# A change to a kernel

A Trainium2 kernel in raw Bass. Each change is traced through the code before it is run; then its result is given, and at the end why.

## The inputs

From the reference program:

~~~python
kernel_name = 'mk_vit_tower_d1_tok_img256_r4_bb9d0c'
~~~

The reference program's inputs, by name, type and shape:

~~~text
x: float32 [32, 64, 75, 3]
L0_tok_A: float32 [75, 75]
L0_tok_W0: float32 [3, 128]
L0_tok_b0: float32 [128]
L0_tok_g0: float32 [128]
L0_tok_be0: float32 [128]
L0_tok_m0: float32 [128]
L0_tok_v0: float32 [128]
L0_tok_W1: float32 [128, 128]
L0_tok_b1: float32 [128]
L0_tok_g1: float32 [128]
L0_tok_be1: float32 [128]
L0_tok_m1: float32 [128]
L0_tok_v1: float32 [128]
L0_tok_W2: float32 [128, 64]
L0_tok_b2: float32 [64]
L0_tok_g2: float32 [64]
L0_tok_be2: float32 [64]
L0_tok_m2: float32 [64]
L0_tok_v2: float32 [64]
L0_attn_ln1_w: float32 [64]
L0_attn_ln1_b: float32 [64]
L0_attn_in_proj_w: float32 [128, 64]
L0_attn_conv_w: float32 [64, 1, 3]
L0_attn_conv_b: float32 [64]
L0_attn_ssm_B: float32 [64, 8]
L0_attn_ssm_C: float32 [64, 8]
L0_attn_ssm_D: float32 [64]
L0_attn_out_proj_w: float32 [64, 64]
L0_attn_ln2_w: float32 [64]
L0_attn_ln2_b: float32 [64]
L0_attn_fc1_w: float32 [256, 64]
L0_attn_fc1_b: float32 [256]
L0_attn_fc2_w: float32 [64, 256]
L0_attn_fc2_b: float32 [64]
L0_ffn_ln1_w: float32 [64]
L0_ffn_ln2_w: float32 [64]
L0_ffn_wq: float32 [64, 64]
L0_ffn_wk: float32 [32, 64]
L0_ffn_wv: float32 [32, 64]
L0_ffn_wo: float32 [64, 64]
L0_ffn_router_w: float32 [8, 64]
L0_ffn_w1: float32 [8, 170, 64]
L0_ffn_w2: float32 [8, 64, 170]
L0_ffn_w3: float32 [8, 170, 64]
~~~

## The kernel

This version passes the check below. Parts that the changes do not touch are left out, as marked.

~~~python
from contextlib import ExitStack
import numpy as np
import concourse.bass as bass
from concourse import mybir
F32 = mybir.dt.float32
F32R = mybir.dt.float32r
BF16 = mybir.dt.bfloat16
ALU = mybir.AluOpType
ACT = mybir.ActivationFunctionType
AX = mybir.AxisListType
P = 128
SEQS, T, V, CIN, C1, C = 32, 64, 75, 3, 128, 64
# ... lines 13 to 15 left out
SF = 12
NSTEP = -(-FRAMES // SF)
SUMS = NSTEP * SF
STEPS = 8
GF = STEPS * SF
GTILES = -(-NSTEP // STEPS)
LOOP = NSTEP // STEPS - 4
REST = NSTEP - LOOP * STEPS
HALF = SF // 2 * V
TRIO = 3 * V
BR = TRIO // 2 + 1
BLOCKS = 2 * SF // 3
PRODUCTS = [(0, 0), (0, 1), (0, 2), (1, 0), (1, 1), (2, 0)]
XR = len(PRODUCTS) * CIN + 3
# ... lines 30 to 42 left out
WARM_START = 4
WARM = (16, 16, 20)
LAG = 3
WEIGH_LAG = LAG + 4
def offsets(parts):
    at, out = 0, {}
    for name, n in parts:
# ... lines 50 to 56 stand in the diff
              ("bd_wo", P), ("wq", P), ("wk", P), ("wv", 2 * NKV * HD), ("router", NE),
              ("fc2_b", C), ("ln1_w", 1), ("ln1_b", 1), ("conv_w", 3), ("conv_b", 1), ("ssm_b", 8),
              ("ssm_c", 8), ("ssm_d", 1), ("ln2_w", 1), ("ln2_b", 1), ("fc1_b", FFB), ("rms1_w", 1),
              ("rms2_w", 1), ("tri", P), ("causal", T), ("rope", P), ("fold", P),
              ("head", NH), ("expert", TILES * NE)]
MOE_PARTS = [("w1", NHID), ("w3", NHID), ("w2", NHB * 2 * C)]
def block_of_hidden(b):
    first, last = b * P, min((b + 1) * P, NHID) - 1
    return last - first + 1, first // HID, last // HID - first // HID + 1
GCN_AT, GCN_N = offsets(GCN_PARTS)
TAIL_AT, TAIL_N = offsets(TAIL_PARTS)
MOE_AT, MOE_N = offsets(MOE_PARTS)
def program(nc, x, gcn, tail, moe, out):
    ctx = ExitStack()
    with ctx:
        def sb(name, shape, dt=F32):
            return ctx.enter_context(nc.sbuf_tensor(name, shape, dt))
        def sem(name):
            return ctx.enter_context(nc.semaphore(name))
# ... lines 76 to 78 left out
        def g(name, rows=P):
            at, n = GCN_AT[name]
            return gcn_sb[0:rows, at:at + n]
        def w(name, r0=0, r1=P):
            at, n = TAIL_AT[name]
            return tail_sb[r0:r1, at:at + n]
# ... lines 85 to 87 left out
        x_tile = sb("x_tile", [V, CIN * GF])
        gx_parts = sb("gx_parts", [GF, 3, CIN, V], BF16)
        gx_rest = sb("gx_rest", [GF, CIN * V])
        gx_rows = nc.dram_tensor("gx_rows", (3, CIN, GF, V), BF16).ap()
        buf_s = sb("buf_s", [P, 2, NH * T])
        buf_p = sb("buf_p", [P, 2, NH * T])
        buf_t = sb("buf_t", [P, CHUNK * NE * C])
        buf_ch = sb("buf_ch", [P, 4, PAIRS * P])
        buf_ff = sb("buf_ff", [P, FFB, PAIRS * P])
        buf_g = sb("buf_g", [P, GF * V // 2])
        gxr = buf_g[0:GROUP, :].bitcast(BF16).rearrange("p (b n) -> p b n", b=2)
        buf_r = sb("buf_r", [P, 8 * HALF], F32R)
# ... lines 100 to 110 stand in the diff
        w1g_l = sb("w1g_l", [P, C1], F32R)
        mean_a = sb("mean_a", [P, V])
        c0 = sb("c0", [XR, C1])
        w0s = sb("w0s", [XR, C1])
        c1 = sb("c1", [P, 1])
        c2 = sb("c2", [P, 2, C])
# ... lines 117 to 124 stand in the diff
        x_new = sb("x_new", [P, TILES, C])
        n_tok = sb("n_tok", [P, TILES, C])
        d_tok = sb("d_tok", [P, TILES, C])
        y_tok = sb("y_tok", [P, TILES, C])
        q_tok = y_tok
        row_a = sb("row_a", [P, TILES])
        row_s = sb("row_s", [P, TILES])
# ... lines 132 to 142 left out
        at = NHB * CT + TILES * 2 * C
        kb = [t.rearrange("p (k q h s) -> p k q h s", k=GT, q=2, h=NH)
              for t in (buf_g[:, 0:n_kb], buf_1[:, at:at + n_kb])]
        vb = buf_1[:, 0:TILES * 4 * 2 * VW]
        n_twice = buf_1[:, NHB * CT:NHB * CT + TILES * 2 * C].rearrange("p (j a c) -> p j a c", j=TILES, a=2)
# ... lines 148 to 165 left out
        hh = buf_1[:, 0:NHB * CT].rearrange("p (b n) -> p b n", b=NHB)
        eo = buf_t
        ps = ctx.enter_context(nc.psum_tensor("ps", [P, 8, 512], F32))
        gcn_loaded, tail_loaded, moe_loaded = sem("gcn_loaded"), sem("tail_loaded"), sem("moe_loaded")
        gcn_rest_loaded, x_loaded = sem("gcn_rest_loaded"), sem("x_loaded")
        gx_summed, gx_part0, gx_left, gx_part1, gx_part2 = (
            sem("gx_summed"), sem("gx_part0"), sem("gx_left"), sem("gx_part1"), sem("gx_part2"))
        ones_ready, rows_stored = sem("ones_ready"), sem("rows_stored")
# ... lines 174 to 187 stand in the diff
            sem("pad_zero"), sem("xz_summed"), sem("xc_copied"), sem("conv_ready"), sem("xc_silu"),
            sem("z_silu"))
        xc_turned, xc_tok_ready, cum_summed, yz_ready, mix_summed, h_new_ready = (
            sem("xc_turned"), sem("xc_tok_ready"), sem("cum_summed"), sem("yz_ready"),
            sem("mix_summed"), sem("h_new_ready"))
        fc1_summed, gelu_ready, fc2_summed = sem("fc1_summed"), sem("gelu_ready"), sem("fc2_summed")
        q_summed, q_ready, k_summed, k_ready, v_summed, v_ready = (
            sem("q_summed"), sem("q_ready"), sem("k_summed"), sem("k_ready"), sem("v_summed"),
            sem("v_ready"))
        vb_zero, vb_ones = sem("vb_zero"), sem("vb_ones")
        kf_summed, kb_ready, s_summed, s_masked, s_shifted, exp_ready, pt_turned, pt_ready = (
            sem("kf_summed"), sem("kb_ready"), sem("s_summed"), sem("s_masked"), sem("s_shifted"),
            sem("exp_ready"), sem("pt_turned"), sem("pt_ready"))
        pv_summed, y_ready, y_turned, y_ch, wo_summed, x4_ready, resid_ready = (
            sem("pv_summed"), sem("y_ready"), sem("y_turned"), sem("y_ch"), sem("wo_summed"),
            sem("x4_ready"), sem("resid_ready"))
        f_turned, f_high, f_ready, wh_ready, wl_ready = (
            sem("f_turned"), sem("f_high"), sem("f_ready"), sem("wh_ready"), sem("wl_ready"))
        lg_summed, lg_ready, lexp_ready = sem("lg_summed"), sem("lg_ready"), sem("lexp_ready")
        e1_summed, e3_summed, silu_ready, hh_ready, eo_summed, eo_free, out_ready, stored = (
            sem("e1_summed"), sem("e3_summed"), sem("silu_ready"), sem("hh_ready"),
            sem("eo_summed"), sem("eo_free"), sem("out_ready"), sem("stored"))
        chunk_summed = sem("chunk_summed")
        dve_chain = sem("dve_chain")
        h1_ps = ps[0:BR, 0:2, :]
        g_ps = ps[:, 2:4, 0:HALF]
        h2_ps = ps[:, 4:6, 0:HALF]
        gx_ps = ps[0:GF, 7, 0:CIN * V]
        def split(ap, a):
            return ap.rearrange("p (a b) -> p a b", a=a)
# ... lines 218 to 220 left out
        def _(sp):
            first = GCN_AT[FIRST][0]
            sp.dma_start(gcn_sb[:, 0:first], gcn[:, 0:first]).then_inc(gcn_loaded, 16)
            sp.dma_start(x_tile[:], x[0:V, :]).then_inc(x_loaded, 16)
            sp.dma_start(gcn_sb[:, first:], gcn[:, first:]).then_inc(gcn_rest_loaded, 16)
            for j in range(GTILES):
# ... lines 227 to 234 left out
                if j + 1 < GTILES:
                    sp.wait_ge(gx_summed, j + 1)
                    sp.dma_start(x_tile[:], x[(j + 1) * V:(j + 2) * V, :]).then_inc(x_loaded, 16)
                sp.wait_ge(rows_stored, 16 * (j + 1))
                for half in range(2):
                    if (2 * j + half) * STEPS // 2 >= NSTEP:
                        continue
                    if j:
                        sp.wait_ge(h1_summed, 2 * (STEPS * (j - 1) + STEPS // 2 * (half + 1)))
                    row = 0
                    for part in range(3):
                        n = 3 - part
                        sp.dma_start(gxr[row:row + n * CIN, half, :],
                                     gx_rows[part:part + 1, :, half * GF // 2:(half + 1) * GF // 2, :]
                                     .rearrange("p c f v -> p c (f v)").to_broadcast([n, CIN, GF // 2 * V])
# ... lines 250 to 261 left out
        def _(pe):
            def gx_sums(j):
                pe.wait_ge(x_loaded, 16 * (j + 1))
                for c in range(CIN):
                    mm = pe.matmul(gx_ps[:, c * V:(c + 1) * V], x_tile[:, c * GF:(c + 1) * GF], g("at", V),
                                   start=True, stop=True)
                mm.then_inc(gx_summed, 1)
            def layer0(s):
                half, k = divmod(s % STEPS, STEPS // 2)
                for b in range(BLOCKS):
# ... lines 272 to 274 left out
                    if b % (BLOCKS // 2) == BLOCKS // 2 - 1:
                        mm.then_inc(h1_summed, 1)
# ... lines 277 to 285 left out
            def layer1(par):
# ... lines 287 to 291 left out
                mm.then_inc(h2_summed, 1)
            pe.wait_ge(gcn_loaded, 16)
            gx_sums(0)
            pe.wait_ge(gcn_rest_loaded, 16)
            pe.matmul(ps[:, 0, 0:V], g("mean_v", V), g("a", V), start=True, stop=True).then_inc(mean_summed, 1)
            for _ in range(WARM_START):
                pe.matmul(ps[:, 6, :], g("w0"), g("bn0")[:, 0:512], start=True, stop=True)
            pe.wait_ge(w0_ready, 1)
            pe.wait_ge(mean_ready, 1)
            pe.wait_ge(rows_loaded[0], LOADS)
            layer0(0)
            pe.wait_ge(h1_ready[0], 1)
            pe.wait_ge(h1_ready[1], 1)
            mix(0)
            layer0(1)
            pe.wait_ge(w1g_low, 1)
            def tile(i, steps):
                at = i * STEPS
                for s in range(steps or STEPS):
                    if not steps or s + 1 < steps:
                        pe.wait_ge(h1_ready[0], at + s + 2)
                        pe.wait_ge(h1_ready[1], at + s + 2)
                    if not steps or s + 2 < steps:
                        if (s + 2) % (STEPS // 2) == 0:
                            j, half = divmod((s + 2) // (STEPS // 2), 2)
                            pe.wait_ge(rows_loaded[half], LOADS * (i + j + 1))
                        layer0(s + 2)
                    pe.wait_ge(g_ready, 2 * (at + s + 1))
                    if not steps or s + 1 < steps:
                        mix((s + 1) % 2)
                    pe.wait_ge(h2_ready, at + s + 1)
                    layer1(s % 2)
                    if s % STEPS == 0 and not (steps and s + STEPS > steps):
                        pe.wait_ge(gx_part2, i + s // STEPS + 1)
                        if s == 3 * STEPS:
                            pe.wait_ge(h_new_ready, 1)
                        gx_sums(i + s // STEPS + 1)
                    if steps:
                        beside(s)
# ... lines 331 to 339 left out
            def last_layer(d, first, tiles):
                for k in tiles:
                    j = HT * d + k
                    bank, at = divmod(k, HT // 2)
                    mm = pe.matmul(ps[:, first + bank, at * 2 * C:(at + 1) * 2 * C], sums[:, j * P:(j + 1) * P],
                                   w2s[:].rearrange("p a c -> p (a c)"), start=True, stop=True)
# ... lines 346 to 402 left out
            def make_values(d):
                if d:
                    pe.wait_ge(s_masked, HT)
                for p in range(HP):
                    for q in range(2):
                        at = HC * d + p * P + q * T
                        for a in range(2):
                            mm = pe.matmul(ps[a * T:(a + 1) * T, 2, (2 * p + q) * C:(2 * p + q + 1) * C],
# ... lines 411 to 419 stand in the diff
                    turn_norm(0, 0)
                if s == 8:
                    mixer_xc(0)
                if s == 9:
                    mixer_z(0)
                if s == 11:
                    turn_xc(0)
                if s == 12:
                    pe.wait_ge(gx_part2, LOOP + 3)
# ... lines 429 to 433 left out
                if s == 19:
                    pe.wait_ge(gx_part2, LOOP + 4)
# ... lines 436 to 458 left out
            with pe.Fori(0, LOOP) as i:
                tile(i, 0)
            tile(LOOP, REST)
            def stay_warm(bank, n):
                for _ in range(n):
                    pe.matmul(ps[:, bank, :], w1g_h[:], w1_h[:, 0:512], start=True, stop=True)
            pe.wait_ge(h2w_free, 2 + (TILES - 1) * P // SF)
# ... lines 466 to 468 left out
            pe.wait_ge(h2w_free, 2 + NSTEP)
            last_layer(1, 0, range(HT - 1, HT))
            pe.wait_ge(kb_ready, 1)
            pe.wait_ge(h2_ready, NSTEP + 1)
# ... lines 473 to 576 left out
            def up(k, step, cols):
                b = step % NHB
                rows = block_of_hidden(b)[0]
                for bank, hi, lo, done, free in ((0, w1_h, w1_l, e1_summed, silu_ready),
# ... lines 581 to 584 left out
                    part = slice(b * P, b * P + rows)
                    pe.matmul(o, hi[:, part], f_r[:, cols], start=True, stop=False)
                    pe.matmul(o, lo[:, part], f_r[:, cols], start=False, stop=True).then_inc(done, 1)
# ... lines 588 to 634 left out
            with pe.Fori(1, TILES // (2 * CHUNK) - 1) as i:
# ... lines 636 to 638 left out
        def _(act):
            def gx_copy(j):
                act.wait_ge(gx_summed, j + 1)
                act.activation(gx_parts[:, 0, :, :].rearrange("f c v -> f (c v)"), gx_ps,
                               ACT.Copy).then_inc(gx_part0, 1)
            def g_copy(k, par):
                for v in range(2):
                    act.wait_ge(g_summed, 2 * k + v + 1)
                    act.activation(gh[:, par, v * HALF:(v + 1) * HALF], g_ps[:, v, :], ACT.Copy).then_inc(g_high, 1)
            def h1_relu(k, par):
                act.wait_ge(h1_summed, 2 * k + 1)
                act.activation(h1[:, par, 0:BLOCKS // 2, :].rearrange("v k c -> v (k c)"), h1_ps[:, 0, :],
                               ACT.Relu).then_inc(h1_ready[0], 1)
            def h1_relu_rest(k, par):
# ... lines 653 to 663 stand in the diff
                act.wait_ge(inverse_ready, guesses[0])
# ... lines 665 to 688 stand in the diff
            def half(d):
                return slice(HC * d, HC * (d + 1))
            def norm_scale(n, d, scale, bias=None):
                act.wait_ge(norm_turned, n + 3 * d + 1)
                if bias is None:
                    act.activation(n_ch[:, half(d)], ps[:, 6, :], ACT.Copy, scale=scale).then_inc(norm_ch, 1)
                else:
                    act.activation(n_ch[:, half(d)], ps[:, 6, :], ACT.Identity, bias=bias,
                                   scale=scale).then_inc(norm_ch, 1)
            def row_guess(d, norms=1):
                rsqrt_guess(row_t[:, 0, 0:norms, HT * d:HT * (d + 1)])
            def copy_xc(d):
                act.wait_ge(xz_summed, 2 * d + 1)
                act.activation(xc_pad[:, HT * d:HT * (d + 1), 2:T + 2],
                               ps[:, 6, :].rearrange("p (q t) -> p q t", t=T), ACT.Copy).then_inc(xc_copied, 1)
# ... lines 704 to 709 left out
            def copy_xc_tok(d):
                act.wait_ge(xc_turned, d + 1)
                act.activation(xc_tok[:, HP * d:HP * (d + 1), :].rearrange("p a b -> p (a b)"), ps[:, 6, :],
                               ACT.Copy).then_inc(xc_tok_ready, 1)
            def gelu(d, fb):
                act.wait_ge(fc1_summed, FFB * d + fb + 1)
                act.activation(ff[:, fb, half(d)], ps[:, 7 - fb % 2, :], ACT.Gelu,
                               bias=w("fc1_b")[:, fb:fb + 1]).then_inc(gelu_ready, 1)
            def key_blocks(n, bank):
# ... lines 719 to 721 left out
                for h in range(NH):
                    a = act.activation(kb[n % 2][:, :, :, h, :].rearrange("p k q s -> p (k q) s"),
                                       split(ps[:, bank, :], 2 * GT), ACT.Copy, scale=w("head")[:, h:h + 1])
                a.then_inc(kb_ready, 1)
            def beside(s):
                if s == 0:
                    act.wait_ge(moe_loaded, 16)
                    act.activation(w1_h[:], m("w1"), ACT.Copy).then_inc(wh_ready, 1)
                if s == 1:
                    act.activation(w3_h[:], m("w3"), ACT.Copy).then_inc(wh_ready, 1)
# ... lines 732 to 762 left out
            with act.Fori(0, LOOP) as i:
                tile(i, 0)
            tile(LOOP, REST)
            beside(REST - 1)
            spread = vb.rearrange("p (n e v) -> p n e v", e=2, v=VW)
            def copy_values(d):
                act.wait_ge(vb_ones, 2)
                act.wait_ge(v_summed, d + 1)
                for a in range(2):
                    rows = slice(a * T, (a + 1) * T)
                    n = HP * 2 * 2 * NKV
                    act.activation(spread[rows, n * d:n * (d + 1), a, 0:HD],
                                   ps[rows, 2, :].rearrange("p (n v) -> p n v", v=HD),
                                   ACT.Copy).then_inc(v_ready, 1)
            def y_copy(d):
                act.wait_ge(y_turned, d + 1)
                act.activation(n_ch[:, half(d)], ps[:, 7, :], ACT.Copy).then_inc(y_ch, 1)
            def attend(d, k):
                a = HT * d + k
                if k < HT:
# ... lines 783 to 785 left out
                    act.activation(pr[:, a % 2, :], sm[:, a % 2, :], ACT.Exp, scale=HD ** -0.5).then_inc(exp_ready, 1)
                if k >= 2:
# ... lines 788 to 790 left out
                    act.activation(pt[:, a % 2, :], ps[:, 4 + a % 2, 0:2 * P], ACT.Copy).then_inc(pt_ready, 1)
# ... lines 792 to 820 left out
            def tokens_high(n):
                act.wait_ge(f_turned, n + 1)
                act.activation(f_r[:, n * GT * P:(n + 1) * GT * P], ps[:, 6, :], ACT.Copy,
                               scale=w("rms2_w")).then_inc(f_high, 1)
# ... lines 825 to 857 left out
                        if ahead == 11:
                            router_exp(1)
            two_chunks(0, False, True)
            with act.Fori(1, TILES // (2 * CHUNK) - 1) as i:
                two_chunks(i, False)
            two_chunks(TILES // (2 * CHUNK) - 1, True)
        @block.gpsimd
# ... lines 865 to 884 stand in the diff
            pool.wait_ge(vb_zero, 1)
            for a in range(2):
                pool.memset(spread[a * T:(a + 1) * T, :, a, HD:VW], 1.0).then_inc(vb_ones, 1)
            pool.wait_ge(vb_ones, 2)
            for n, (hi, lo, name) in enumerate(((w1_h, w1_l, "w1"), (w3_h, w3_l, "w3"))):
                pool.wait_ge(wh_ready, n + 1)
                pool.tensor_tensor(lo[:], m(name), hi[:].bitcast(F32), ALU.subtract).then_inc(wl_ready, 1)
            for d in range(2):
                tiles = slice(HT * d, HT * (d + 1))
                pool.wait_ge(x4_ready, d + 1)
                pool.tensor_tensor(h_tok[:, tiles, :], x_new[:, tiles, :], h_new[:, tiles, :],
                                   ALU.add).then_inc(resid_ready, 1)
        @block.vector
        def _(dve):
            chain = [0]
            def link(ins):
                chain[0] += 1
                ins.then_inc(dve_chain, 1)
                dve.wait_ge(dve_chain, chain[0])
            def bcast(ap, n):
                return ap.rearrange("p (a o) -> p a o", o=1).to_broadcast([ap.shape[0], ap.shape[1], n])
            def gx_left_parts(j):
                dve.wait_ge(gx_part0, j + 1)
                part = [gx_parts[:, n, :, :].rearrange("f c v -> f (c v)") for n in range(3)]
                dve.tensor_tensor(gx_rest[:], gx_ps, part[0], ALU.subtract).then_inc(gx_left, 1)
                dve.wait_ge(gx_left, j + 1)
                dve.tensor_copy(part[1], gx_rest[:]).then_inc(gx_part1, 1)
                dve.wait_ge(gx_part1, j + 1)
                dve.tensor_tensor(part[2], gx_rest[:], part[1], ALU.subtract).then_inc(gx_part2, 1)
            dve.wait_ge(gcn_loaded, 16)
# ... lines 915 to 921 stand in the diff
                if invert:
                    dve.reciprocal(t[:, 0, :], e).then_inc(inverse_ready, 1)
                dve.wait_ge(guess_ready, guesses[0])
                link(dve.tensor_tensor(t[:, 1, :], t[:, 0, :], t[:, 0, :], ALU.mult))
                link(dve.scalar_tensor_tensor(out=t[:, 1, :], in0=t[:, 1, :], scalar=-0.5, in1=e,
                                              op0=ALU.mult, op1=ALU.mult))
                link(dve.scalar_tensor_tensor(out=t[:, 1, :], in0=t[:, 1, :], scalar=1.5, in1=t[:, 0, :],
                                              op0=ALU.add, op1=ALU.mult))
# ... lines 930 to 936 stand in the diff
                link(dve.tensor_tensor(c, c, s, ALU.mult))
                return dve.tensor_tensor(c, c, bn[:, 4 * n:5 * n], ALU.add)
            link(bn_shift(s0, c0[:], bn0, C1))
            link(dve.tensor_tensor(w0s[:], g("w0", XR), s0, ALU.mult))
            link(dve.scalar_tensor_tensor(out=w0s[:], in0=c0[:], scalar=g("bias_row", XR), in1=w0s[:],
                                          op0=ALU.mult, op1=ALU.add))
            part = g("part", XR)
            left = w0s[:]
            for n in range(2):
                link(dve.tensor_copy(w0_p[:, n, :], left))
                link(dve.tensor_tensor(w0_t[:, n, :], left, w0_p[:, n, :], ALU.subtract))
                left = w0_t[:, n, :]
            link(dve.tensor_scalar(left, left, part[:, 2:3], None, ALU.mult))
            link(dve.scalar_tensor_tensor(out=left, in0=w0_p[:, 1, :], scalar=part[:, 1:2], in1=left,
                                          op0=ALU.mult, op1=ALU.add))
            dve.scalar_tensor_tensor(out=w0_b[:], in0=w0_p[:, 0, :], scalar=part[:, 0:1], in1=left,
# ... lines 953 to 962 stand in the diff
                    cols = slice(v * HALF, (v + 1) * HALF)
# ... lines 964 to 997 stand in the diff
                        beside(s)
            def tiles(t, d):
                return t[:, HT * d:HT * (d + 1), :]
            def tile_cols(t, d):
                return tiles(t, d).rearrange("p j c -> p (j c)")
            def half(t, d):
                return t[:, HC * d:HC * (d + 1)]
            def row(ap):
                return ap.rearrange("p (a c) -> p a c", a=1).to_broadcast([P, HT, C])
            def mean_square(src, d, eps, then=None):
                rows = slice(HT * d, HT * (d + 1))
                link(dve.tensor_tensor(tiles(q_tok, d), src, src, ALU.mult))
                link(dve.tensor_reduce(row_s[:, rows], tiles(q_tok, d), AX.X, ALU.add))
                if then is not None:
                    dve.tensor_scalar(row_v[:, 1, rows], row_s[:, rows], (1.0 + then) / C, eps * then,
                                      ALU.mult, ALU.add)
                link(dve.tensor_scalar(row_v[:, 0, rows], row_s[:, rows], 1.0 / C, eps, ALU.mult, ALU.add))
# ... lines 1015 to 1020 left out
            def times_row(src, dst, d, norm=0):
                return dve.tensor_tensor(dst, src, bcast(row_t[:, 1, norm, HT * d:HT * (d + 1)], C), ALU.mult)
            def centre(src, d):
                mean = row_a[:, HT * d:HT * (d + 1)]
                link(dve.tensor_reduce(mean, src, AX.X, ALU.add))
                link(dve.tensor_scalar(mean, mean, -1.0 / C, None, ALU.mult))
                link(dve.tensor_tensor(tiles(d_tok, d), src, bcast(mean, C), ALU.add))
            def h_tokens(d, first):
                both = ps[:, first:first + 2, :].rearrange("p b (j a c) -> p (b j) a c", a=2, c=C)
                dve.wait_ge(h_summed, d + 1)
                link(dve.tensor_tensor(tiles(d_tok, d), both[:, :, 1, :], row(c2[:, 1, :]), ALU.add))
            def h_residual(d, first):
                both = ps[:, first:first + 2, :].rearrange("p b (j a c) -> p (b j) a c", a=2, c=C)
                link(dve.tensor_tensor(tiles(h_tok, d), both[:, :, 0, :], row(c2_b[:]), ALU.add))
# ... lines 1035 to 1043 left out
            def convolve(d):
# ... lines 1045 to 1047 left out
                link(dve.tensor_scalar(cv, pad[:, :, 2:T + 2], cw[:, 2:3], w("conv_b"), ALU.mult, ALU.add))
                link(dve.scalar_tensor_tensor(out=c2nd, in0=pad[:, :, 1:T + 1], scalar=cw[:, 1:2], in1=cv,
                                              op0=ALU.mult, op1=ALU.add))
                dve.scalar_tensor_tensor(out=cv, in0=pad[:, :, 0:T], scalar=cw[:, 0:1], in1=c2nd,
                                         op0=ALU.mult, op1=ALU.add).then_inc(conv_ready, 1)
            def skip(d):
                dve.wait_ge(xc_silu, d + 1)
                link(dve.tensor_scalar(half(cv_ch, d), half(xc_ch, d), w("ssm_d"), None, ALU.mult))
            def gate_y(d):
                dve.wait_ge(cum_summed, d + 1)
                link(dve.scalar_tensor_tensor(out=half(cv_ch, d), in0=ps[:, 7, :], scalar=bcs[:, 0:1],
                                              in1=half(cv_ch, d), op0=ALU.mult, op1=ALU.add))
                dve.wait_ge(z_silu, d + 1)
                dve.tensor_tensor(half(cw_ch, d), half(cv_ch, d), half(z_ch, d), ALU.mult).then_inc(yz_ready, 1)
            def add_mixer(d):
                dve.wait_ge(mix_summed, d + 1)
                link(dve.tensor_tensor(tile_cols(x_new, d), tile_cols(x_tok, d), ps[:, 6, :], ALU.add))
                centre(tiles(x_new, d), d)
            def add_x(d):
                link(dve.tensor_tensor(tiles(h_tok, d), tiles(h_tok, d), tiles(x_new, d), ALU.add))
            def add_mlp(d):
                dve.wait_ge(fc2_summed, d + 1)
                dve.tensor_tensor(tile_cols(h_new, d), tile_cols(h_tok, d), ps[:, 7, :],
                                  ALU.add).then_inc(h_new_ready, 1)
                dve.wait_ge(h_new_ready, d + 1)
                centre(tiles(h_new, d), d)
            rope = w("rope").rearrange("p (a t) -> p a t", a=1).to_broadcast([P, HP, P])
            def rotate(d, par, keys, bank):
                o, summed, ready = (kk, k_summed, k_ready) if keys else (qq, q_summed, q_ready)
                dve.wait_ge(summed, 2 * d + par + 1)
                dve.tensor_tensor(split(o[:, par, HC * d:HC * (d + 1)], HP), split(ps[:, bank, :], HP), rope,
                                  ALU.mult).then_inc(ready, 1)
            def beside(s):
                if s in (7, 16, 24):
                    gx_left_parts(LOOP + 1 + -(-s // STEPS))
                if s == 0:
                    link(bn_shift(s2, c2[:, 0, :], bn2, C))
                    link(dve.tensor_tensor(w2s[:, 0, :], g("w2"), s2, ALU.mult))
                    for n, t in enumerate((w2s, c2)):
                        link(dve.tensor_reduce(w2m[:, n:n + 1], t[:, 0, :], AX.X, ALU.add))
                        link(dve.scalar_tensor_tensor(out=t[:, 1, :], in0=w2m[:, n:n + 1].to_broadcast([P, C]), scalar=-1.0 / C,
# ... lines 1089 to 1098 stand in the diff
                    measure(0, 1e-5, 1e-5)
                if s == 4:
                    normalise(0, 2)
                if s == 5:
                    layer_norm_x(0)
                if s == 8:
                    convolve(0)
                if s == 9:
                    skip(0)
                if s == 11:
                    gate_y(0)
                if s == 13:
                    add_mixer(0)
                if s == 14:
                    measure(0, 1e-5)
                if s == 15:
                    normalise(0)
                if s == 17:
                    add_x(0)
                if s == 21:
                    add_mlp(0)
                if s == 22:
                    measure(0, 1e-5, 1e-6)
                if s == 23:
                    normalise(0, 2)
                if s == 24:
                    layer_norm_x(0)
                if 26 <= s < 30:
                    rotate(0, (s - 26) // 2, s % 2, 6 + s % 2)
            with dve.Fori(0, LOOP) as i:
                tile(i, 0)
            tile(LOOP, REST)
            causal = w("causal").rearrange("p (a s) -> p a s", a=1).to_broadcast([P, NH, T])
            def shift(a):
                s = split(sm[:, a % 2, :], NH)
                dve.wait_ge(s_summed, a + 1)
                if a >= 2:
                    dve.wait_ge(exp_ready, a - 1)
                dve.tensor_tensor(s, split(ps[:, 2 + a % 2, 0:NH * T], NH), causal, ALU.add).then_inc(s_masked, 1)
                dve.wait_ge(s_masked, a + 1)
                link(dve.tensor_reduce(mx[:, a % 2, :], s, AX.X, ALU.max))
                dve.tensor_tensor(s, s, bcast(mx[:, a % 2, :], T), ALU.subtract).then_inc(s_shifted, 1)
            def divide(n):
# ... lines 1142 to 1146 left out
                dve.tensor_tensor(y_tok[:, HT * d + par:HT * (d + 1):2, :].rearrange("p k (h v) -> p k h v", h=NH),
                                  o[:, :, :, 0:HD], r.to_broadcast([P, GT, NH, HD]), ALU.mult).then_inc(y_ready, 1)
            def add_attention(d):
                dve.wait_ge(wo_summed, d + 1)
                dve.tensor_tensor(tile_cols(x_new, d), tile_cols(x_tok, d), ps[:, 7, :], ALU.add).then_inc(x4_ready, 1)
                dve.wait_ge(x4_ready, d + 1)
                mean_square(tiles(x_new, d), d, 1e-6)
            def scale_twice(d, invert=True):
                row_rsqrt(d, 1, invert)
                dve.tensor_tensor(n_twice[:, HT * d:HT * (d + 1), :, :],
                                  tiles(x_new, d).rearrange("p j (a c) -> p j a c", a=1).to_broadcast([P, HT, 2, C]),
                                  row_t[:, 1, 0, HT * d:HT * (d + 1)].rearrange("p (j a c) -> p j a c", a=1, c=1)
                                  .to_broadcast([P, HT, 2, C]), ALU.mult).then_inc(norm_ready, 1)
# ... lines 1160 to 1188 left out
            def hidden(k, step):
# ... lines 1190 to 1193 left out
                dve.tensor_tensor(hh[0:rows, b, :], act_h[0:rows, step % 2, :], ps[0:rows, 2 + step % 2, 0:CT],
                                  ALU.mult).then_inc(hh_ready, 1)
            def tokens_low(n):
                cols = slice(n * GT * P, (n + 1) * GT * P)
                dve.wait_ge(f_high, n + 1)
                dve.scalar_tensor_tensor(out=f_r[C:, cols], in0=ps[C:, 6, :], scalar=w("rms2_w", C, P),
                                         in1=f_r[C:, cols].bitcast(F32), op0=ALU.mult,
                                         op1=ALU.subtract).then_inc(f_ready, 1)
            all_expert = w("expert").rearrange("p (j e) -> p j e", e=NE)
            def router_logits(d):
# ... lines 1204 to 1209 left out
                dve.tensor_tensor(l, l, bcast(largest, NE), ALU.subtract).then_inc(lg_ready, 1)
# ... lines 1211 to 1260 left out
            dve.nop().then_inc(eo_free, 4)
# ... lines 1262 to 1274 left out
            def weigh(i, c, piece, last):
                n = i * 2 + c
                at = n * CHUNK
                t = piece % CHUNK
                if piece < CHUNK:
                    one = slice(at + t, at + t + 1) if last else bass.ds(at + t, 1)
                    if t == 0:
                        dve.wait_ge(eo_summed, n + 1)
                    dve.tensor_tensor(eo[:, t * NE * C:(t + 1) * NE * C].rearrange("p (t e c) -> p t e c", t=1, e=NE),
                                      ps[:, 4 + CHUNK * c + t:5 + CHUNK * c + t, :].rearrange("p t (e c) -> p t e c", e=NE),
                                      gate[:, one, :].rearrange("p t (e c) -> p t e c", c=1)
                                      .to_broadcast([P, 1, NE, C]), ALU.mult).then_inc(eo_free, 1)
                else:
                    dve.wait_ge(eo_free, 4 + 2 * n + t + 1)
                    dve.tensor_reduce(n_tok[:, CHUNK * c + t:CHUNK * c + t + 1, :],
                                      eo[:, t * NE * C:(t + 1) * NE * C].rearrange("p (t e c) -> p t c e", t=1, e=NE),
                                      AX.X, ALU.add).then_inc(chunk_summed, 1)
                    if t == CHUNK - 1:
                        two = slice(at, at + CHUNK) if last else bass.ds(at, CHUNK)
                        dve.wait_ge(chunk_summed, CHUNK * (n + 1))
                        dve.tensor_tensor(y_tok[:, two, :], n_tok[:, CHUNK * c:CHUNK * (c + 1), :], h_tok[:, two, :],
                                          ALU.add).then_inc(out_ready, 1)
            def two_chunks(i, last, first=False):
                for step in range(2 * NHB):
# ... lines 1299 to 1302 left out
                    if 0 <= piece < 2 * CHUNK and c >= 0:
                        weigh(i, c, piece, last)
# ... lines 1305 to 1318 left out
            with dve.Fori(1, TILES // (2 * CHUNK) - 1) as i:
                two_chunks(i, False)
            two_chunks(TILES // (2 * CHUNK) - 1, True)
def layout(inputs):
    f = {k: np.asarray(v) for k, v in inputs.items()}
    tok = lambda n: f["L0_tok_" + n]
    at = lambda n: f["L0_attn_" + n]
    fn = lambda n: f["L0_ffn_" + n]
    bn = lambda i, rows: np.concatenate([np.broadcast_to(tok(f"{n}{i}"), (rows, tok(f"{n}{i}").shape[0]))
# ... lines 1328 to 1334 left out
    w0 = np.zeros((XR, C1), np.float32)
    w0[:XR - 3] = np.tile(tok("W0"), (len(PRODUCTS), 1))
    takes = np.concatenate([np.repeat([part for _, part in PRODUCTS], CIN), np.arange(3)])
    mix = np.zeros((BR, 2, 2 * V), np.float32)
    for b in range(2):
        for r in range(b, BR):
            frame, v = divmod(b * (BR - 1) + r, V)
            mix[r, b, (frame - b) * V:(frame - b + 1) * V] = tok("A")[:, v]
# ... lines 1343 to 1348 stand in the diff
        "mix": mix, "ident": np.eye(P, dtype=np.float32), "mean_v": np.full((V, P), 1.0 / V, np.float32),
    }, GCN_AT, GCN_N)
    x = np.zeros((GTILES * GF, V, CIN), np.float32)
    x[:FRAMES] = f["x"].reshape(FRAMES, V, CIN)
    x = x.reshape(GTILES, GF, V, CIN).transpose(0, 2, 3, 1).reshape(GTILES * V, CIN * GF)
    def diag2(a):
        out = np.zeros((2 * a.shape[0], 2 * a.shape[1]), np.float32)
# ... lines 1356 to 1374 left out
    tail = pack({
# ... lines 1376 to 1382 left out
        "fc2_b": np.broadcast_to(at("fc2_b"), (P, C)),
# ... lines 1384 to 1401 left out
    moe = pack({
        "w1": up(fn("w1")), "w3": up(fn("w3")),
# ... lines 1404 to 1416 left out
~~~

## The check

Each version is built for the chip and then run in the instruction-level simulator with its race detector on. The run must end, and the outputs must be finite and agree with the reference within bounds. A version can fail by a data race, a semaphore race, a deadlock, NaN or inf, wrong values, a read of memory that it has not written, or a refusal by the build. The simulator fills memory that was never written with NaN and refuses most reads of bytes that still belong to an earlier tile.

## Change 1, to the kernel above

~~~diff
--- before.py
+++ after.py
@@ -50,7 +50,7 @@
         out[name] = (at, n)
         at += n
     return out, at
-GCN_PARTS = [("at", V), ("w0", C1), ("bn0", 5 * C1), ("bn1", 5), ("bn2", 5 * C), ("bias_row", 1), ("part", 3),
+GCN_PARTS = [("at", V), ("w0", C1), ("bn0", 5 * C1), ("bn1", 5), ("bn2", 5 * C), ("bn1_row", 2 * C1), ("bias_row", 1), ("part", 3),
              ("a", V), ("mean_v", P), ("mix", 2 * 2 * V), ("w1", C1), ("w2", C), ("ident", P)]
 FIRST = "a"
 TAIL_PARTS = [("bd_xc", P), ("bd_z", P), ("bd_out", P), ("bd_fc1", FFB * P), ("bd_fc2", FFB * P),
@@ -100,11 +100,11 @@
         buf_1 = sb("buf_1", [P, 2 * BLOCKS * C1 + 8 * HALF + SUMS])
         w0_b = sb("w0_b", [XR, C1], BF16)
         w0_p = sb("w0_p", [XR, 2, C1], BF16)
-        w0_t = sb("w0_t", [XR, 2, C1])
         at = 2 * BLOCKS * C1
         h1 = buf_1[0:BR, 0:at].rearrange("v (b k c) -> v b k c", b=2, c=C1)
-        h2, h2w = (buf_1[:, at + n * 4 * HALF:at + (n + 1) * 4 * HALF].rearrange("p (b n) -> p b n", b=2)
-                   for n in range(2))
+        h2w = buf_1[:, at + 4 * HALF:at + 8 * HALF].rearrange("p (b n) -> p b n", b=2)
+        w1s, lift = buf_1[:, at:at + C1], buf_1[:, at + C1:at + C1 + P]
+        w0_t = buf_1[0:XR, at + C1 + P:at + 3 * C1 + P].rearrange("p (n c) -> p n c", n=2)
         sums = buf_1[:, at + 8 * HALF:at + 8 * HALF + SUMS]
         gh, gl = (buf_r[:, n * 4 * HALF:(n + 1) * 4 * HALF].rearrange("p (b n) -> p b n", b=2) for n in range(2))
         w1g_h = sb("w1g_h", [P, C1], F32R)
@@ -117,8 +117,10 @@
         c2_b = sb("c2_b", [P, C])
         w2s = sb("w2s", [P, 2, C])
         w2m = sb("w2m", [P, 2])
-        bn_e = sb("bn_e", [P, C1 + 1 + C])
-        bn_t = sb("bn_t", [P, 2, C1 + 1 + C])
+        bn_e = sb("bn_e", [P, C1 + 1 + C + C1])
+        bn_t = sb("bn_t", [P, 2, C1 + 1 + C + C1])
+        floor_1 = sb("floor_1", [P, 1])
+        mean_sum = sb("mean_sum", [P, 1])
         h_tok = sb("h_tok", [P, TILES, C])
         h_new = sb("h_new", [P, TILES, C])
         x_tok = sb("x_tok", [P, TILES, C])
@@ -174,14 +176,15 @@
         rows_loaded = [sem("rows_loaded_a"), sem("rows_loaded_b")]
         mean_summed, mean_ready = sem("mean_summed"), sem("mean_ready")
         inverse_ready, guess_ready = sem("inverse_ready"), sem("guess_ready")
-        w0_ready, w1g_high, w1g_low, bn1_ready, w2_ready = (
-            sem("w0_ready"), sem("w1g_high"), sem("w1g_low"), sem("bn1_ready"), sem("w2_ready"))
+        w0_ready, w1g_high, w1g_low, w2_ready = (
+            sem("w0_ready"), sem("w1g_high"), sem("w1g_low"), sem("w2_ready"))
         g_high = sem("g_high")
         h1_summed = sem("h1_summed")
         h1_ready = [sem("h1_ready_a"), sem("h1_ready_b")]
         g_summed, g_ready = sem("g_summed"), sem("g_ready")
         h2_summed, h2_ready = sem("h2_summed"), sem("h2_ready")
-        h2_free, h2w_free = sem("h2_free"), sem("h2w_free")
+        h2w_free = sem("h2w_free")
+        w1_scaled, lift_summed, lift_added = sem("w1_scaled"), sem("lift_summed"), sem("lift_added")
         h_summed = sem("h_summed")
         norm_ready, norm_turned, norm_ch = sem("norm_ready"), sem("norm_turned"), sem("norm_ch")
         pad_zero, xz_summed, xc_copied, conv_ready, xc_silu, z_silu = (
@@ -411,9 +414,13 @@
                                            n_ch[:, at:at + T], w("wv"), start=True, stop=True)
                 mm.then_inc(v_summed, 1)
             def beside(s):
+                if s == 2:
+                    pe.wait_ge(w2_ready, 1)
+                    pe.matmul(ps[:, 6, 0:2 * C], lift, w2s[:].rearrange("p a c -> p (a c)"),
+                              start=True, stop=True).then_inc(lift_summed, 1)
                 if s == 3:
                     pe.wait_ge(tail_loaded, 16)
-                    pe.wait_ge(w2_ready, 1)
+                    pe.wait_ge(lift_added, 1)
                     pe.wait_ge(gx_part2, LOOP + 2)
                     last_layer(0, 6, range(HT))
                 if s == 7:
@@ -653,11 +660,6 @@
                 act.wait_ge(h1_summed, 2 * k + 2)
                 act.activation(h1[:, par, BLOCKS // 2:, :].rearrange("v k c -> v (k c)"), h1_ps[:, 1, :],
                                ACT.Relu).then_inc(h1_ready[1], 1)
-            def h2_relu(k, par):
-                act.wait_ge(h2_summed, k + 1)
-                act.wait_ge(h2_free, k + 1)
-                act.activation(split(h2[:, par, :], 2), h2_ps, ACT.Relu, bias=c1[:, 0:1],
-                               scale=bn_t[:, 1, C1:C1 + 1]).then_inc(h2_ready, 1)
             guesses = [0]
             def rsqrt_guess(t):
                 guesses[0] += 1
@@ -665,24 +667,23 @@
                 act.activation(t, t, ACT.Sqrt).then_inc(guess_ready, 1)
             gx_copy(0)
             rsqrt_guess(bn_t[:, 0, :])
-            act.wait_ge(gcn_rest_loaded, 16)
-            act.activation(w1g_h[:], g("w1"), ACT.Copy).then_inc(w1g_high, 1)
             h1_relu(0, 0)
+            h1_relu_rest(0, 0)
+            act.wait_ge(w1_scaled, 1)
+            act.activation(w1g_h[:], w1s, ACT.Copy).then_inc(w1g_high, 1)
             g_copy(0, 0)
             h1_relu(1, 1)
-            act.wait_ge(bn1_ready, 1)
+            h1_relu_rest(1, 1)
             def tile(i, steps):
                 at = i * STEPS
                 for s in range(steps or STEPS):
                     if not steps or s + 2 < steps:
                         h1_relu(at + s + 2, s % 2)
-                        if steps and s + 2 >= 4:
-                            h1_relu_rest(at + s + 2, s % 2)
+                        h1_relu_rest(at + s + 2, s % 2)
                     if not steps or s + 1 < steps:
                         g_copy(at + s + 1, (s + 1) % 2)
                     if steps and s:
                         beside(s - 1)
-                    h2_relu(at + s, s % 2)
                     if s % STEPS == 0 and not (steps and s + STEPS > steps):
                         act.wait_ge(rows_stored, 16 * (i + s // STEPS + 1))
                         gx_copy(i + s // STEPS + 1)
@@ -865,20 +866,6 @@
         def _(pool):
             pool.memset(gxr, 1.0).then_inc(ones_ready, 1)
             pool.memset(xc_pad[:, :, 0:2], 0.0).then_inc(pad_zero, 1)
-            def tile(i, steps):
-                for s in range(steps):
-                    k = i * STEPS + s
-                    pool.wait_ge(h2_ready, k + 2)
-                    pool.wait_ge(h2w_free, k + 1)
-                    pool.tensor_tensor(split(h2w[:, s % 2, :], SF), split(h2[:, s % 2, :], SF),
-                                       mean_a[:].rearrange("p (a v) -> p a v", a=1).to_broadcast([P, SF, V]),
-                                       ALU.mult).then_inc(h2_free, 1)
-            pool.wait_ge(mean_ready, 1)
-            pool.nop().then_inc(h2_free, 2)
-            pool.nop().then_inc(h2_ready, 1)
-            with pool.Fori(0, LOOP) as i:
-                tile(i, STEPS)
-            tile(LOOP, REST - 1)
             spread = vb.rearrange("p (n e v) -> p n e v", e=2, v=VW)
             pool.wait_ge(h_summed, 2)
             pool.memset(vb, 0.0).then_inc(vb_zero, 1)
@@ -915,7 +902,8 @@
             bn0, bn1, bn2 = g("bn0", XR), g("bn1"), g("bn2")
             dve.tensor_scalar(bn_e[:, 0:C1], g("bn0")[:, C1:2 * C1], 1e-5, None, ALU.add)
             dve.tensor_scalar(bn_e[:, C1:C1 + 1], bn1[:, 1:2], 1e-5, None, ALU.add)
-            link(dve.tensor_scalar(bn_e[:, C1 + 1:], bn2[:, C:2 * C], 1e-5, None, ALU.add))
+            dve.tensor_scalar(bn_e[:, C1 + 1 + C:], g("bn1_row")[:, C1:2 * C1], 1e-5, None, ALU.add)
+            link(dve.tensor_scalar(bn_e[:, C1 + 1:C1 + 1 + C], bn2[:, C:2 * C], 1e-5, None, ALU.add))
             guesses = [0]
             def rsqrt(e, t, invert=True):
                 guesses[0] += 1
@@ -930,7 +918,8 @@
             dve.reciprocal(bn_t[:, 0, :], bn_e[:]).then_inc(inverse_ready, 1)
             gx_left_parts(0)
             rsqrt(bn_e[:], bn_t, False)
-            s0, s1, s2 = bn_t[0:XR, 1, 0:C1], bn_t[:, 1, C1:C1 + 1], bn_t[:, 1, C1 + 1:]
+            s0, s1, s2 = bn_t[0:XR, 1, 0:C1], bn_t[:, 1, C1:C1 + 1], bn_t[:, 1, C1 + 1:C1 + 1 + C]
+            s1_row = bn_t[:, 1, C1 + 1 + C:]
             def bn_shift(s, c, bn, n):
                 link(dve.tensor_tensor(s, s, bn[:, 0:n], ALU.mult))
                 link(dve.tensor_tensor(c, bn[:, 2 * n:3 * n], bn[:, 3 * n:4 * n], ALU.subtract))
@@ -953,10 +942,18 @@
                                      op0=ALU.mult, op1=ALU.add).then_inc(w0_ready, 1)
             dve.wait_ge(mean_summed, 1)
             dve.tensor_copy(mean_a[:], ps[:, 0, 0:V]).then_inc(mean_ready, 1)
-            bn_shift(s1, c1[:], bn1, 1).then_inc(bn1_ready, 1)
+            link(dve.tensor_tensor(s1_row, s1_row, g("bn1_row")[:, 0:C1], ALU.mult))
             dve.wait_ge(gcn_rest_loaded, 16)
+            dve.tensor_tensor(w1s, g("w1"), s1_row, ALU.mult).then_inc(w1_scaled, 1)
+            link(bn_shift(s1, c1[:], bn1, 1))
+            dve.wait_ge(mean_ready, 1)
+            link(dve.tensor_reduce(mean_sum[:], mean_a[:], AX.X, ALU.add))
+            link(dve.tensor_scalar(floor_1[:], c1[:], -1.0, None, ALU.mult))
+            link(dve.tensor_tensor(lift, c1[:, 0:1].to_broadcast([P, P]), mean_sum[:, 0:1].to_broadcast([P, P]),
+                                   ALU.mult))
             dve.wait_ge(w1g_high, 1)
-            dve.tensor_tensor(w1g_l[:], g("w1"), w1g_h[:].bitcast(F32), ALU.subtract).then_inc(w1g_low, 1)
+            dve.tensor_tensor(w1g_l[:], w1s, w1g_h[:].bitcast(F32), ALU.subtract).then_inc(w1g_low, 1)
+            dve.nop().then_inc(h2_ready, 1)
             dve.nop().then_inc(h2w_free, 2)
             def g_low_part(k, par):
                 for v in range(2):
@@ -964,34 +961,26 @@
                     dve.wait_ge(g_high, 2 * k + v + 1)
                     dve.tensor_tensor(gl[:, par, cols], g_ps[:, v, :], gh[:, par, cols].bitcast(F32),
                                       ALU.subtract).then_inc(g_ready, 1)
-            def h1_relu(k, par):
-                dve.wait_ge(h1_summed, 2 * k + 2)
-                dve.tensor_scalar(h1[:, par, BLOCKS // 2:, :].rearrange("v k c -> v (k c)"), h1_ps[:, 1, :],
-                                  0.0, None, ALU.max).then_inc(h1_ready[1], 1)
-            def weigh_last(k, par):
+            frames = lambda ap: ap.rearrange("p a (f v) -> p a f v", v=V)
+            def weigh(k, par):
+                dve.wait_ge(h2_summed, k + 1)
+                dve.wait_ge(h2w_free, k + 1)
+                dve.scalar_tensor_tensor(out=frames(split(h2w[:, par, :], 2)), in0=frames(h2_ps), scalar=floor_1[:, 0:1],
+                                         in1=mean_a[:].rearrange("p (a f v) -> p a f v", a=1, f=1)
+                                         .to_broadcast([P, 2, SF // 2, V]),
+                                         op0=ALU.max, op1=ALU.mult).then_inc(h2_ready, 1)
+            def vertex_sum(k, par, col):
                 dve.wait_ge(h2_ready, k + 2)
-                dve.wait_ge(h2w_free, k + 1)
-                dve.tensor_tensor(split(h2w[:, par, :], SF), split(h2[:, par, :], SF),
-                                  mean_a[:].rearrange("p (a v) -> p a v", a=1).to_broadcast([P, SF, V]),
-                                  ALU.mult).then_inc(h2_free, 1)
-            def vertex_sum(k, par, col):
-                dve.wait_ge(h2_free, k + 3)
                 dve.tensor_reduce(sums[:, col], split(h2w[:, par, :], SF), AX.X, ALU.add).then_inc(h2w_free, 1)
-            for k in range(4):
-                h1_relu(k, k % 2)
-                if k:
-                    g_low_part(k - 1, (k - 1) % 2)
+            g_low_part(0, 0)
             def tile(i, steps):
                 at = i * STEPS
                 for s in range(steps or STEPS):
-                    if not steps:
-                        h1_relu(at + s + 4, s % 2)
+                    if not steps or s + 1 < steps:
+                        g_low_part(at + s + 1, (s + 1) % 2)
                     col = bass.ds(i * GF + s * SF, SF) if not steps else slice(i * GF + s * SF, i * GF + (s + 1) * SF)
-                    if s + 1 == steps:
-                        weigh_last(at + s, s % 2)
+                    weigh(at + s, s % 2)
                     vertex_sum(at + s, s % 2, col)
-                    if not steps or s + 3 < steps:
-                        g_low_part(at + s + 3, (s + 3) % 2)
                     if s == 0:
                         gx_left_parts(i + 1)
                     if steps:
@@ -1089,10 +1078,14 @@
                                                       in1=t[:, 0, :], op0=ALU.mult, op1=ALU.add))
                     dve.nop().then_inc(w2_ready, 1)
                     dve.wait_ge(tail_loaded, 16)
-                    link(dve.tensor_tensor(c2_b[:], c2[:, 0, :], w("fc2_b"), ALU.add))
                     link(dve.tensor_tensor(bc[:], w("ssm_b"), w("ssm_c"), ALU.mult))
                     link(dve.tensor_reduce(bcs[:], bc[:], AX.X, ALU.add))
                 if s == 2:
+                    dve.wait_ge(lift_summed, 1)
+                    both = c2[:].rearrange("p a c -> p (a c)")
+                    dve.tensor_tensor(both, both, ps[:, 6, 0:2 * C], ALU.add).then_inc(lift_added, 1)
+                    dve.wait_ge(lift_added, 1)
+                    link(dve.tensor_tensor(c2_b[:], c2[:, 0, :], w("fc2_b"), ALU.add))
                     h_tokens(0, 6)
                     h_residual(0, 6)
                 if s == 3:
@@ -1343,6 +1336,7 @@
     gcn = pack({
         "at": tok("A").T, "a": tok("A"), "w1": tok("W1"), "w2": tok("W2"), "w0": w0,
         "bn0": bn(0, P), "bn2": bn(2, P),
+        "bn1_row": bn(1, P)[:, :2 * C1],
         "bn1": np.stack([tok(f"{n}1") for n in ("g", "v", "b", "m", "be")], axis=1),
         "bias_row": (np.arange(XR) >= XR - 3).astype(np.float32)[:, None],
         "part": (takes[:, None] == np.arange(3)[None, :]).astype(np.float32),
~~~

### Trace

1. Hunks in order.
   - `GCN_PARTS` gains `bn1_row` (256 columns) before `FIRST`.
   - `w0_t` moves into `buf_1`; `h2` goes; `w1s` and `lift` take its bytes.
   - `bn_e` and `bn_t` grow by C1; `floor_1` and `mean_sum` are new.
   - Semaphores `bn1_ready` and `h2_free` go; `w1_scaled`, `lift_summed`, `lift_added` come.
   - PE `beside(2)` adds a matmul into bank 6; `beside(3)` waits `lift_added`.
   - ACT loses `h2_relu`, takes every `h1_relu_rest`, and copies `w1s` into `w1g_h`.
   - Pool loses its multiply loop.
   - DVE scales w1, builds `lift`, gains `weigh`, loses `h1_relu`, and runs `g_low_part` one step ahead rather than three.
   - `c2_b` moves to `beside(2)`; `layout` packs `bn1_row`.

2. Constants. `tile_cols` against one bank gives HT·64 = 512, so HT = 8, TILES = 16, 2048 frames. NSTEP = 171, LOOP = 17, REST = 35, and the tail starts at step 136.

3. Bytes in `buf_1`. Here `at` = 2·8·128 = 2048. `w1s` is 2048..2175, `lift` 2176..2303, `w0_t` 2304..2559 on 21 rows, and `h2w` starts at 2048+1800 = 3848. h1 ends at 2048, so the early writers are disjoint. Later, `pool.memset(vb, 0.0)` waits `h_summed` 2, which PE raises well after its only `lift` matmul. Per-partition growth, counting the tensors' own bytes alone, is 1024+512+1024+8−1024 = 1544 bytes; the total cannot be formed.

4. `bn1_row` lies before "a", so `gcn_loaded` covers it. `bn(1, P)[:, :2*C1]` holds g, then v, in the order `bn_shift` uses for bn0. `bn_e` is now written over all four ranges: C1, one column, C, and C1. The last of those writes is linked before `dve.reciprocal`. No `bn_t` column is left unwritten.

5. Algebra. W1's columns are scaled by s1, so `h2_ps` holds s1·y. `max(s1·y, -c1)` equals relu(s1·y+c1) − c1. Weighted by `mean_a` and summed, this lacks c1·`mean_sum`. `lift` holds that value in every column, so `lift.T @ w2s` gives each row the missing term for both the plain and the centred half. `c2` receives it in `beside(2)`, before `c2_b`, `h_tokens` and `h_residual` read it. The values agree.

6. Start order. ACT does `h1_relu(0)`, the rest, then waits `w1_scaled`. DVE reaches `w1_scaled` after `w0_ready` and `mean_ready`, neither of which needs ACT's h1. PE `layer0(0)` needs those two and the rows. Then `w1g_high` releases DVE, `w1g_low` releases PE, and `mix(0)` needs only h1. No ring. `w1g_l` reads `w1s` after `w1g_high`, itself after `w1_scaled`, so the unlinked write is ordered.

7. Steady counts. `h2_ready` is 1 from the nop and k+2 after `weigh(k)`. PE waits at+s+1 before `layer1`, so `weigh(k-1)` has drained banks 4 and 5. `h2w_free` is 2, then k+3 after `vertex_sum(k)`; `weigh(k)` waits k+1, so slot k%2 was summed at k−2. Step 0: 1 and 2. Step 100: PE waits 101, `weigh(99)` gives 101. Last: `pe.wait_ge(h2_ready, NSTEP + 1)` = 172, and `weigh(170)` gives 172.

8. h1 on ACT alone: `h1_ready[1]` gets 2 + 136 + 33 = 171 increments, matching PE's waits. ACT reads bank 0 or 1 only after `h1_summed` for that half; PE refills them only after both ready counts. `h1_relu(k+2)` reuses mix(k)'s slot, and PE issued mix(k) before `layer0(k+2)`; the Trainium skill's TensorE page says matmuls complete in program order.

9. Does the shorter lead of `g_low_part` starve PE? At step s DVE does g_low(s+1), which needs mix(s+1). PE issues that before `layer1(s)`, after `g_ready` for s, already given. So `weigh(s)` is reachable. With DVE stopped in `beside(s)`, PE can finish step s+1: it needs g_low(s+1) and `weigh(s)`, both done. PE cannot pass its `g_ready` wait in s+2.

10. Tail dependencies against that limit.
    - `beside(2)` on DVE waits `lift_summed` from PE `beside(2)`, then `h_summed` from PE `beside(3)`. PE step 3 needs `g_ready` 2(at+4), from DVE step 2, and `h2_ready` at+4, from `weigh(at+2)`. Both are done.
    - `beside(7)` runs `gx_left_parts(LOOP+2)`, needing PE step 8's `gx_sums`. Step 8 needs g_low(at+8) and `weigh(at+7)`, both in DVE step 7. ACT step 8 needs mix(9), also reachable.
    - s = 16 and 24 need the sums of the same step.
    - `gate_y` at 11 apparently follows the PE work at 12, one step on.
    - ACT `beside(b)` runs in ACT step b+1 after mix(b+2), in PE step b+1, so DVE `beside(s)` may depend on ACT `beside(s)`. Several ACT and PE tail steps are left out; no printed pair exceeds the limit.

11. Bank 6. PE's earlier writer there is the warm-up, in its own queue. DVE reads after `lift_summed`; `last_layer(0, 6, ...)` waits `lift_added`, raised by that read's instruction. `lift` was linked and `w2_ready` follows the links, so PE reads complete operands.

12. Removed waits. ACT's wait on `gcn_rest_loaded` guarded g("w1"), now read by DVE, which keeps that wait. `h2_relu`'s wait on `h2_summed` is matched for later ACT work by `g_copy(s+1)`, whose mix follows `layer1(s-1)`; only the last ACT `beside` calls lose something, and their lines are left out. Pool's remaining work waits on `h_summed`.

13. Is `weigh` a legal operation? One tensor input is in PSUM, `mean_a` and the pointer scalar are in SBUF, and all start at partition 0 in fp32. Its access patterns have three free dimensions, yet f and v merge in `h2_ps`, a and f merge at step 0 in `mean_a`, and the output is contiguous. The Trainium skill does not give this instruction's dimension limit; nothing printed refuses it.

14. Weighing. No printed fault remains. The riskiest access is the `lift` path in the tail with reduced lead, closed by `pe.wait_ge(lift_added, 1)` and by g_low(at+3) already issued. What is left is unprinted tail pairing and the builder's view of `weigh`. The forecast is that the version will pass.

Verdict before the run: it passes the check (chance of passing: 81 in 100).

### Result

The version was refused by the build.

~~~text
AssertionError: scalar_tensor_tensor: in1 lowers to [[75, 128], [0, 2], [0, 6], [1, 75]], which has 3 free dimensions of more than one element; the compiler back end takes at most two besides the partition dimension (contiguous dimensions merge: slice or rearrange the operand so that they do, or issue one scalar_tensor_tensor per outer index) (the compiler back end: "ScalarTensorTensor instruction requires 2D or 3D inputs")
  line 884, in program: @block.vector
  line 1122, in _: tile(i, 0)
  line 982, in tile: weigh(at + s, s % 2)
  line 968, in weigh: dve.scalar_tensor_tensor(out=frames(split(h2w[:, par, :], 2)), in0=frames(h2_ps), scalar=floor_1[:, 0:1],
~~~

## Trying a fix

The build refuses in1 of the `scalar_tensor_tensor` in `weigh`, called from the first `tile(i, 0)`. In the lowered pattern [75, 128] is the partition dimension; [0, 2], [0, 6] and [1, 75] are its free dimensions. They come from change 1's `.to_broadcast([P, 2, SF // 2, V])` of `mean_a`. Step 13 expected a and f to merge at step 0; the message shows that the builder keeps the two broadcast dimensions apart, which makes three against a limit of two. `in0` needs its own outer dimension, since `h2_ps` lies in two banks of 512 columns with 450 used in each. A repair therefore has to drop the bank dimension from all operands: one instruction per bank, with `mean_a` broadcast over SF // 2 = 6 frames. `h2_ready` must still rise once per step, after both halves. No other changed printed `scalar_tensor_tensor` has this pattern.

~~~diff
--- before.py
+++ after.py
@@ -962,12 +962,14 @@
                     dve.tensor_tensor(gl[:, par, cols], g_ps[:, v, :], gh[:, par, cols].bitcast(F32),
                                       ALU.subtract).then_inc(g_ready, 1)
-            frames = lambda ap: ap.rearrange("p a (f v) -> p a f v", v=V)
             def weigh(k, par):
                 dve.wait_ge(h2_summed, k + 1)
                 dve.wait_ge(h2w_free, k + 1)
-                dve.scalar_tensor_tensor(out=frames(split(h2w[:, par, :], 2)), in0=frames(h2_ps), scalar=floor_1[:, 0:1],
-                                         in1=mean_a[:].rearrange("p (a f v) -> p a f v", a=1, f=1)
-                                         .to_broadcast([P, 2, SF // 2, V]),
-                                         op0=ALU.max, op1=ALU.mult).then_inc(h2_ready, 1)
+                for v in range(2):
+                    ins = dve.scalar_tensor_tensor(out=split(h2w[:, par, v * HALF:(v + 1) * HALF], SF // 2),
+                                                   in0=split(h2_ps[:, v, :], SF // 2), scalar=floor_1[:, 0:1],
+                                                   in1=mean_a[:].rearrange("p (a v) -> p a v", a=1)
+                                                   .to_broadcast([P, SF // 2, V]),
+                                                   op0=ALU.max, op1=ALU.mult)
+                ins.then_inc(h2_ready, 1)
             def vertex_sum(k, par, col):
                 dve.wait_ge(h2_ready, k + 2)
~~~

Each half now has in1 as [0, 6], [1, 75]: two free dimensions, with `in0` and the output of the same shape. Only the second half raises `h2_ready`, so every count stands. The first half relies on in-order completion, as the unlinked `bn_e` writes before their linked last one already do. The remaining risk is what the refusal hid: races or deadlock in left-out tail steps. A pass is more likely than not. Chance of passing: 75 in 100.

The patched version deadlocked.

~~~text
DeadlockException: Deadlock detected!
simulate(): machine quiescent with 63 timeline(s) still parked — deadlock:
  core 0 I-3062: parked on SemWait { wait: SyncWait { sync_type: semaphore, id: 126, ant_name: Some("g_summed"), wait_mode: sem_ge_imm, wait_value: Some(287), wait_reg: None }, receive_overhead_ns: 8 }
  core 0 I-3064: parked on DeviceAcquire { device: Engine { engine: Activation, component: WAIT_STAGE }, role: OTHER, parts: DeviceParts { mask: 65535, mode: 0 } }
  core 0 I-3066: parked on DeviceAcquire { device: Engine { engine: Activation, component: WAIT_STAGE }, role: OTHER, parts: DeviceParts { mask: 65535, mode: 0 } }
  core 0 I-3068: parked on DeviceAcquire { device: Engine { engine: Activation, component: WAIT_STAGE }, role: OTHER, parts: DeviceParts { mask: 65535, mode: 0 } }
[cut]
~~~

### A second try, on top of the first

The first fault is gone: the build accepts `weigh`, and a deadlock that it hid now shows. The printed message is cut after the Activation entries. The first waits for `g_summed` 287 = 2·143 + 1: `g_copy(143)` in ACT's tail step 6, ahead of ACT's `beside(5)`. PE issues mix(143) in step 6, after `g_ready` 286, so after `g_low_part(142)`, which change 1 put in DVE step 5, behind DVE `beside(4)`. That is `normalise(0, 2)`; likely it waits for a guess from ACT `beside(5)`. This closes the ring. In the kernel above DVE ran three steps ahead. A lead of three would now stop at `lift_added`: `g_low_part(at + 5)` before DVE `beside(2)` needs PE past `beside(3)`. A lead of two suits both.

~~~diff
--- before.py
+++ after.py
@@ -976,12 +976,13 @@
                 dve.tensor_reduce(sums[:, col], split(h2w[:, par, :], SF), AX.X, ALU.add).then_inc(h2w_free, 1)
             g_low_part(0, 0)
+            g_low_part(1, 1)
             def tile(i, steps):
                 at = i * STEPS
                 for s in range(steps or STEPS):
-                    if not steps or s + 1 < steps:
-                        g_low_part(at + s + 1, (s + 1) % 2)
                     col = bass.ds(i * GF + s * SF, SF) if not steps else slice(i * GF + s * SF, i * GF + (s + 1) * SF)
                     weigh(at + s, s % 2)
                     vertex_sum(at + s, s % 2, col)
+                    if not steps or s + 2 < steps:
+                        g_low_part(at + s + 2, s % 2)
                     if s == 0:
                         gx_left_parts(i + 1)
~~~

Before DVE `beside(s)`, `g_low_part(at + s + 2)` and `weigh(at + s)` are done, so PE reaches mix(at + s + 3) and ACT reaches `beside(s + 1)`. The slot of `gl` is free, since mix(k + 2) follows `layer1(k)`. All 171 parts are still issued once. PE cannot finish step s + 2 while DVE stands in `beside(s)`; a left-out dependency on PE `beside(s + 2)` or ACT `beside(s + 2)` would still deadlock. A pass is somewhat more likely than not. Chance of passing: 64 in 100.

The patched version passed the check.

The pass confirms the shape of `weigh` and that a lead of two ends this deadlock, with all waits kept; it was not run on a chip. It does not confirm the wait for a guess in ACT `beside(5)`, which rests on left-out lines. The patch cures both faults and gives up the single instruction per step in `weigh`. The first try's "has to drop the bank dimension" is too strong: a copy of `mean_a` repeated over SF // 2 frames, broadcast over the two banks, would also lower to two free dimensions. The alternative of restoring a lead of three was argued from printed lines and not run.

## Why change 1 failed

The rule comes from the build's message: a `scalar_tensor_tensor` operand may have at most two free dimensions of more than one element, after contiguous ones merge. Before the change, Pool's and DVE's `tensor_tensor` read `mean_a` as `[P, SF, V]`, which has two.

The second fault follows from how far DVE has issued `g_low_part` when it enters `beside(s)`. PE waits for `g_ready` of step t before it issues mix(t + 1), and ACT's `g_copy(t + 1)` precedes ACT's `beside(t - 1)`. With DVE stopped in `beside(s)`, a lead of one therefore lets ACT reach `beside(s)` and no further; a lead of two lets it reach `beside(s + 1)`. The longer lead protected the tail before the change. The run shows that one step was too few; the ACT line that DVE waited for is likely the guess for `normalise(0, 2)`, and is left out.

On a chip. The build refuses this version, so no program exists and nothing reaches a chip.

The trace in hindsight. Step 13 is false about `mean_a`. It saw three free dimensions in `.to_broadcast([P, 2, SF // 2, V])` and then merged a and f "at step 0 in `mean_a`", which the builder does not do. It also let "nothing printed refuses it" support a pass, although the exact limit had not been established. The new shape had no printed precedent at that rank: `weigh_last` was a `tensor_tensor`, and the printed `scalar_tensor_tensor` calls with visible views have at most two free dimensions.

Step 10 derived the right limit, that DVE `beside(s)` may depend on ACT `beside(s)`, but let the printed pairs stand for the left-out ones. The deadlock shows that the tail needed more. The shortened lead was itself printed, as `at + s + 3` turned into `at + s + 1`, and was the warning.

Step 14 says "No printed fault remains", which is false, and ranks the `lift` path as riskiest. It did name both real doubts: the unprinted tail pairing and the builder's view of `weigh`. In the patched version the algebra of step 5 and the `lift` waits of step 11 passed the check.

To carry over. When a change folds work into `scalar_tensor_tensor`, count each operand's free dimensions as lowered. Allow at most two of more than one element besides the partition dimension, after contiguous ones merge, and do not assume that a broadcast's step-0 dimensions merge. When a change shortens an engine's lead, treat every unseen wait that the old lead allowed as a possible deadlock.
